# A change to a kernel

A Trainium2 kernel in raw Bass. Each change is traced through the code before it is run; then its result is given, and at the end why.

## The inputs

From the reference program:

~~~python
kernel_name = 'mk_gnn_resnorm_d2_gnn_r8_ac1039'
_drawn_inputs = setup_inputs
def setup_inputs(seed: int=0):
    np.random.seed(seed)
    _w = jnp.asarray
    def _rec_inputs():
        import jax
        import jax.numpy as jnp
        _gk = jax.random.key(seed)
        x = -0.0009044 + 1 * jax.random.normal(jax.random.fold_in(_gk, 1), (12500, 32), jnp.float32)
        src = jax.random.randint(jax.random.fold_in(_gk, 2), (400000,), 0, 12500, jnp.int32)
        dst = jax.random.randint(jax.random.fold_in(_gk, 3), (400000,), 0, 12500, jnp.int32)
        _o = jnp.argsort(dst, stable=True)
        src = src[_o]
        dst = dst[_o]
        edge_attr_32 = -9.77346e-05 + 0.999888 * jax.random.normal(jax.random.fold_in(_gk, 12), (400000, 32), jnp.float32)
        return (x, src, dst, edge_attr_32)
    x, src, dst, edge_attr_32 = _rec_inputs()
    def _L0_gnn_setup():
        import jax, jax.numpy as jnp
        import numpy as np
        N_NODES = 6250
        N_EDGES = 200000
        D_FEAT = 32
        key = jax.random.key(seed)
        k1, k2, k3, k4 = jax.random.split(key, 4)
        node_feat = jax.random.normal(k1, (N_NODES, D_FEAT), dtype=jnp.float32)
        edge_feat = jax.random.normal(k2, (N_EDGES, D_FEAT), dtype=jnp.float32)
        eps = jnp.zeros((1,), dtype=jnp.float32)
        src = jax.random.randint(k3, (N_EDGES,), 0, N_NODES, dtype=jnp.int64)
        dst = jax.random.randint(k4, (N_EDGES,), 0, N_NODES, dtype=jnp.int64)
        return {'node_feat': node_feat, 'edge_feat': edge_feat, 'eps': eps, 'src': src, 'dst': dst}
    _L0_gnn_all = _L0_gnn_setup()
    _L0_gnn_in = {k: v for k, v in _L0_gnn_all.items() if k in ('eps',)}
    del _L0_gnn_all
    def _L1_gnn_setup():
        import jax, jax.numpy as jnp
        import numpy as np
        N_NODES = 12500
        key = jax.random.key(seed)
        k1, k2, k3 = jax.random.split(key, 3)
        node_f = jax.random.normal(k1, (N_NODES, 32), dtype=jnp.float32)
        src = jax.random.randint(k2, (200000,), 0, N_NODES, dtype=jnp.int64)
        dst = jax.random.randint(k3, (200000,), 0, N_NODES, dtype=jnp.int64)
        return {'node_f': node_f, 'src': src, 'dst': dst}
    _L1_gnn_all = _L1_gnn_setup()
    _L1_gnn_in = {k: v for k, v in _L1_gnn_all.items() if k in ()}
    del _L1_gnn_all
    return {'x': x, 'src': src, 'dst': dst, 'edge_attr_32': edge_attr_32, 'L0_gnn_eps': _L0_gnn_in['eps']}
def setup_inputs(seed=0):
    import zlib
    import numpy as np
    out = dict(_drawn_inputs(seed))
    spreads = {}
    factors = {}
    for name, (base, spread) in spreads.items():
        noise = np.random.default_rng([zlib.crc32(name.encode()), seed]).standard_normal(out[name].shape)
        drawn = base * np.exp(spread * noise) if base else spread * noise
        out[name] = jnp.asarray(drawn.astype(out[name].dtype))
    for name, factor in factors.items():
        out[name] = (out[name] * factor).astype(out[name].dtype)
    return out
~~~

## The kernel

This version passes the check below. Parts that the changes do not touch are left out, as marked.

~~~python
import concourse.bass as bass
from concourse import mybir
from contextlib import ExitStack
F32, BF16, F16, I32, U32 = mybir.dt.float32, mybir.dt.bfloat16, mybir.dt.float16, mybir.dt.int32, mybir.dt.uint32
ALU = mybir.AluOpType
ACT = mybir.ActivationFunctionType
AX = mybir.AxisListType
P = 128
PARTS = 3
SPAN = 5
LN_EPS = 1e-5
ROUND = 12582912.0
def build(nc, x, src, dst, edge, eps, out, table, x1):
    N, D = x.shape
    E = src.shape[0]
    J = 25
    GE = P * J
    G = E // GE
    W = P
    X = 32
    L = X - 1
    WD = 108
    Y = 512 - WD
    YQ = Y // 4
    C = -(-N // P)
    DE = D + 1
    D3 = PARTS * D
    TAIL = N - (P - 1) * C
    JA = 13
    R = X + D3
    BANDS = [(0, P - 16), (P - 16, P - 1)]
    NC = G
    TP = 100
    JT = GE // TP
    KEYS = C * SPAN
    CH = 8
    CC, CS = C // 2, CH * SPAN
    HB = JT // CH - 1
    BT, LT = HB * CH, CH
    BP, CP, LP = BT // 2, CH // 2, LT // 2
    HT = [JT // 2, JT - JT // 2]
    HS = [n * SPAN for n in HT]
# ... lines 43 to 48 left out
    degree_d = nc.dram_tensor("degree_d", (L * Y,), F32, kind="Internal").ap()
    with ExitStack() as ctx:
        def allocators(stack):
            return (lambda name, shape, dt=F32: stack.enter_context(nc.sbuf_tensor(name, shape, dt)),
                    lambda name: stack.enter_context(nc.psum_tensor(name, [P, 512], F32)))
        sb, pb = allocators(ctx)
        def sem(name):
            return ctx.enter_context(nc.semaphore(name))
# ... lines 57 to 61 left out
        ident = sb("ident", [P, P])
# ... lines 63 to 69 left out
        eps_t = sb("eps_t", [P, 1])
        ln_eps = sb("ln_eps", [P, 1])
        acc = sb("acc", [DE, P * C + W])
        r_out = sb("r_out", [P, C])
        r_in = sb("r_in", [P, C])
        x_parts = sb("x_parts", [P, C, D3], BF16)
# ... lines 76 to 79 left out
        degree = sb("degree", [X, Y])
# ... lines 81 to 84 left out
        s_x = sem("s_x")
# ... lines 86 to 91 left out
        s_out = sem("s_out")
# ... lines 93 to 101 left out
        V, A, PE = Tally(s_v), Tally(s_a), Tally(s_pe)
# ... lines 103 to 111 left out
        def load_indices(sp, g, n, src_d, dst_d, base_d, s):
# ... lines 113 to 115 left out
            if base_d is not None:
                sp.dma_start(base_d, dst[bass.ds(e0, 1)].unsqueeze(0).to_broadcast([P, 1])).then_inc(s, 16)
# ... lines 118 to 121 left out
        def gathers(gp, j0, j1, nodes, rows_d, src_d, s):
            for j in range(j0, j1):
                gp.indirect_dma_start(
                    rows_d[:, j, :], None, nodes,
                    bass.IndirectOffsetOnAxis(ap=src_d[:, j:j + 1].bitcast(U32), axis=0),
                ).then_inc(s, 16)
        big = sb("big", [P, HB * C * CS])
        x_0 = big[:, 0:C * D].rearrange("p (c d) -> p c d", d=D)
        rstd = sb("rstd", [P, C])
        zeros = sb("zeros", [P, 1])
        scratch = x_parts[:, :, :].rearrange("p c d -> p (c d)")
        iota_i = scratch[:, 0:2 * P].bitcast(I32)
        keys_i = scratch[:, 3 * P:3 * P + 2 * KEYS].bitcast(I32)
        key_16 = scratch[:, 3 * P + 2 * KEYS:3 * P + 3 * KEYS].bitcast(F16)
        with nc.Block() as block:
            @block.gpsimd
            def _(gp):
                gp.iota(iota_i, [[1, P]], base=0, channel_multiplier=0).then_inc(s_const, 1)
                gp.iota(col_i[:, :], [[0, 1]], base=0, channel_multiplier=1).then_inc(s_const, 1)
                gp.iota(keys_i, [[1, KEYS]], base=0, channel_multiplier=0).then_inc(s_const, 1)
            @block.vector
            def _(ve):
                V(ve.memset(ones[:, :], 1.0))
                V(ve.memset(zeros[:, :], 0.0))
                n = V(ve.memset(fold_r[:, :], 0.0))
                ve.wait_ge(s_v, n)
                V(ve.memset(fold_r[0:1, D:DE], 1.0))
                V(ve.memset(ones_row[:, :], 1.0))
                V(ve.memset(ln_eps[:, :], LN_EPS))
                ve.wait_ge(s_const, 3)
                V(ve.tensor_copy(iota[:, :], iota_i))
                n = V(ve.tensor_copy(key_16, keys_i))
                ve.wait_ge(s_v, n)
                V(ve.tensor_copy(row_words, key_16.bitcast(F32)))
                V(ve.tensor_copy(col[:, :], col_i[:, :]))
                for q, m in enumerate((D, SPAN)):
                    n = V(ve.tensor_scalar(high[:, q:q + 1], col_i[:, :], 0.5 - m / 2, 1.0 / m, ALU.add, ALU.mult))
                ve.wait_ge(s_v, n)
                n = V(ve.tensor_scalar(high[:, :], high[:, :], ROUND, ROUND, ALU.add, ALU.subtract))
# ... lines 161 to 170 left out
        def load_counts(sp, slot, use, h):
            sp.dma_start(counts[:, slot, 0:HB, h * CC:(h + 1) * CC, :].rearrange("p q c d -> p q (c d)"),
                         stash[slot][bass.ds(use, 1), :, :, h, :].squeeze(0)).then_inc(l_load[slot][h], 16)
        def layer_0():
# ... lines 175 to 196 left out
            with ExitStack() as own:
# ... lines 198 to 311 left out
                def part(n, h):
                    j0, j1 = HALVES[h]
                    return msg[:, j0:j1, X + n * D:X + (n + 1) * D]
                def half(h):
                    return sum_ps[:, 0:HALVES[h][1] - HALVES[h][0], :]
                with nc.Block() as block:
# ... lines 318 to 325 left out
                        def chunk(g, k, q):
                            r = (k * HB + q) % 2
                            if not (isinstance(g, int) and g == 0 and q < 2):
                                ve.wait_ge(z_built[(q - 1) % HB * CP - 1], g if q < 2 else g + 1)
                            one_hot(ve, b_hot[:, r, :, :], hk_g[:, k, 0, q * CH:(q + 1) * CH, :], iota_ps)
                            one_hot(ve, key_hot[:, r, :, :], hk_g[:, k, 1, q * CH:(q + 1) * CH, :], iota_ps).then_inc(z_chunk[q], 1)
# ... lines 332 to 340 left out
                            def left(h):
                                ve.wait_ge(z_part0[h], g)
                                ve.scalar_tensor_tensor(half(h), half(h), 0.0, part(0, h), ALU.max, ALU.subtract).then_inc(z_left[h], 1)
                            def last_part(h):
                                ve.wait_ge(z_part1[h], g)
                                ve.tensor_tensor(part(2, h), half(h), part(1, h), ALU.subtract).then_inc(z_part2[h], 1)
# ... lines 347 to 456 left out
                        def step(g, slot, u):
                            if builds(g):
                                loaded(gp, z_in, z_in0, slot, u + 1, IN)
                                gp.sem_inc(s_mark, 1)
                                if not isinstance(g, int) or g >= 4:
                                    gp.wait_ge(z_sum[1], g - 3)
                                    gp.sem_inc(s_mark, 1)
                                if not isinstance(g, int) or g >= 2:
                                    gp.wait_ge(z_agg, g - 1)
                                    gp.sem_inc(s_mark, 1)
                                gathers(gp, 0, J, x[:, :], rows[:, slot, :, :], src_t[:, slot, :], z_rows[slot])
# ... lines 468 to 521 left out
                    def _(te):
                        te.wait_ge(s_v, n_const)
                        prepare_pe(te)
                        def step(g, slot, u):
# ... lines 526 to 529 left out
                            def sum_up(j0, j1):
# ... lines 531 to 538 left out
                                if j1 == J:
                                    last.then_inc(z_agg, 1)
# ... lines 541 to 544 left out
                            for n in range(BP):
# ... lines 546 to 554 left out
                                for b in range(2):
                                    t = n % CP * 2 + b
                                    last = te.matmul(built[n % 2][:, b, 0:KEYS], b_hot[:, r, t, :], key_hot[:, r, t, :], start=True, stop=True)
                                last.then_inc(z_built[n], 1)
# ... lines 559 to 561 left out
                        turns(te, step)
                general_sums(0, x[:, :], J, DE, (src_t, dst_t, rows, quot, hot[:, :, 0:W], agg_bank[:, 0:W]), edge_t, msg[:, :, X:R], msg[:, :, 0:1])
        n_first = n_keys = n_base = n_bad = n_ready = 0
        def layer_1():
# ... lines 566 to 572 stand in the diff
                        step(i * 2 + (2 + slot), slot, i + 1)
                for k in range(2 + 2 * pairs, last + 1):
                    step(k, k % 2, k // 2)
            def within(k, lo, hi):
                return not isinstance(k, int) or lo <= k <= hi
            with ExitStack() as own:
                sb, pb = allocators(own)
                src_t = sb("src_1", [P, 1, J1], I32)
                dst_t = sb("dst_1", [P, 1, J1], I32)
                rows = sb("rows_1", [P, 1, J1, D3], BF16)
                rel = sb("rel_1", [P, J1])
# ... lines 584 to 590 stand in the diff
                place_hot = sb("place_hot", [HS[0], 2, W], BF16)
                built = [own.enter_context(nc.psum_tensor(f"built_1{k}", [P, 2, 512], F32)) for k in range(2)]
                sums = [pb(f"applied{k}") for k in range(2)]
                applied = [bank[0:D3, 0:JT * SPAN] for bank in sums]
                agg = sums[0][0:D, 0:W]
                small = pb("small")
                slot_ps = small[0:HS[0], 0:2 * D].rearrange("s (h d) -> s h d", d=D)
                put = small[0:D, 2 * D:2 * D + W]
                l_keys = sem("l_keys")
                l_chunk = sem("l_chunk")
                l_part = sem("l_part")
                l_place = sem("l_place")
                l_moved = sem("l_moved")
                l_clear = sem("l_clear")
                l_root = sem("l_root")
                l_rin = sem("l_rin")
                l_built = sem("l_built")
                l_half = sem("l_half")
                l_slot = sem("l_slot")
# ... lines 610 to 615 stand in the diff
                        def step(k, slot, use):
                            if not within(k, 2, NC - 1):
                                return
# ... lines 619 to 625 stand in the diff
                        def chunk(k, slot):
                            ve.tensor_copy(hk_g[:, slot, :, :, :], hk_all[:, :, BT:JT, bass.ds(k, 1)].to_broadcast([TP, 2, LT, 2])).then_inc(l_keys, 1)
                            ve.wait_ge(l_keys, k + 1)
                            if within(k, 2, NC - 1):
                                ve.wait_ge(l_built, k * LP - LP)
# ... lines 631 to 638 stand in the diff
                                ve.wait_ge(l_slot, k - 1)
                                ve.tensor_copy(slots[:, :, 0, :], slot_ps).then_inc(l_part, 1)
                                ve.wait_ge(l_part, k * 3 - 5)
                                ve.tensor_tensor(slot_left[:, :, :], slot_ps, slots[:, :, 0, :], ALU.subtract).then_inc(l_part, 1)
# ... lines 643 to 645 left out
                                ve.tensor_tensor(slots[:, :, 2, :], slot_left[:, :, :], slots[:, :, 1, :], ALU.subtract).then_inc(l_place, 1)
                            if within(k, 0, NC - 2):
                                chunk(k + 1, 1 - slot)
                            if within(k, 2, NC + 1):
                                first = ve.value_load(first_i[0:1, bass.ds(k - 2, 1)], min_val=0, max_val=N - 1)
                                ve.wait_ge(l_put, k - 1)
                                if isinstance(k, int) and k == 2:
                                    ve.wait_ge(l_clear, 1)
                                ve.wait_ge(l_moved, k - 1)
                                window = acc[0:D, bass.ds(first, W)]
                                ve.tensor_tensor(window, window, put, ALU.add).then_inc(l_moved, 1)
                            if isinstance(k, int) and k == NC:
# ... lines 658 to 663 stand in the diff
                        def step(k, slot, use):
                            if isinstance(k, int) and k == NC:
                                sc.activation(r_in[:, :], r_in[:, :], ACT.Sqrt).then_inc(l_root, 1)
                            if within(k, 0, NC - 1):
                                for n in range(LP):
                                    d0 = n * 2 * SPAN
# ... lines 670 to 682 stand in the diff
                        def step(k, slot, use):
                            other = 1 - slot
                            building = within(k, 0, NC - 1)
                            applying = within(k, 1, NC)
                            placing = within(k, 2, NC + 1)
                            def build(n):
                                if not building:
                                    return
                                if n == 0:
                                    te.wait_ge(l_chunk, k + 1)
                                if not (isinstance(k, int) and k * LP + n < 2):
                                    te.wait_ge(l_counts, k * LP + (n - 1))
                                for b in range(2):
                                    t = 2 * n + b
                                    last = te.matmul(built[n % 2][:, b, 0:KEYS], hi_hot[:, slot, t, :], key_hot[:, slot, t, :], start=True, stop=True)
                                last.then_inc(l_built, 1)
                            def apply(c0, c1):
                                if not applying:
                                    return
                                if c0 == 0:
# ... lines 703 to 708 stand in the diff
                                    last = te.matmul(applied[slot].rearrange("m (q d) -> m q d", d=CS), x_parts[:, c, :],
                                                     counts[:, other, :, c, :], start=(c == 0), stop=(c == C - 1))
                                if c1 % CC == 0:
                                    last.then_inc(l_half, 1)
                            def fold_slots():
# ... lines 714 to 717 left out
                                for h in range(2):
                                    last = te.matmul(slot_ps[:, h, :], prod[:, h * HS[0]:h * HS[0] + HS[h]],
                                                     fold[:, :], start=True, stop=True)
                                last.then_inc(l_slot, 1)
                            def put_slots():
# ... lines 723 to 725 left out
                                for h in range(2):
                                    for m in range(PARTS):
                                        last = te.matmul(put, slots[:, h, m, :], place_hot[:, h, :], start=(h + m == 0), stop=(h + m == PARTS))
                                last.then_inc(l_put, 1)
                            apply(0, CC // 2)
# ... lines 731 to 733 left out
                            apply(CC // 2, CC)
                            build(2)
                            apply(CC, CC + CC // 2)
# ... lines 737 to 742 stand in the diff
            groups = E // (n * P)
            assert groups * n * P == E
            src_t, dst_t, rows, rel, dst_hot, agg = buffers
            v0 = V.n
# ... lines 747 to 750 left out
            with nc.Block() as block:
# ... lines 752 to 758 left out
                def _(sp):
                    if layer == 1:
                        sp.wait_ge(s_out, 32)
                    with when_lost(sp):
                        with sp.Fori(0, groups) as g:
                            sp.wait_ge(g_v, g * VT + 1)
                            load_indices(sp, g, n, src_t[:, 0, 0:n], dst_t[:, 0, 0:n], None, g_in)
                            if layer == 0:
                                load_edges(sp, g, edge_t[:, 0, :, :], g_in)
                @block.gpsimd
                def _(gp):
                    with when_lost(gp):
                        with gp.Fori(0, groups) as g:
                            gp.wait_ge(g_in, (g + 1) * IN)
                            gp.sem_inc(s_mark, 1)
                            gathers(gp, 0, n, nodes, rows[:, 0, :, :], src_t[:, 0, :], g_rows)
                @block.vector
                def _(ve):
                    with when_lost(ve):
                        ve.memset(acc[0:M, :], 0.0).then_inc(g_v, 1)
                        with ve.Fori(0, groups) as g:
# ... lines 780 to 789 left out
                            with ve.Fori(0, C) as w:
# ... lines 791 to 797 left out
                                ve.tensor_tensor(window, window, agg[0:M, :], ALU.add).then_inc(g_v, 1)
                if layer == 0:
                    @block.scalar
                    def _(sc):
                        with when_lost(sc):
                            with sc.Fori(0, groups) as g:
                                sc.wait_ge(g_v, g * VT + 3)
                                sc.activation(msg[:, :, 0:D], edge_t[:, 0, :, :], ACT.Relu).then_inc(g_a, 1)
                                sc.wait_ge(g_v, g * VT + 4)
                                sc.activation(msg[:, :, D:2 * D], edge_t[:, 0, :, :], ACT.Copy).then_inc(g_a, 1)
                @block.tensor
                def _(te):
                    with when_lost(te):
                        with te.Fori(0, groups) as g:
# ... lines 812 to 814 left out
                            with te.Fori(0, C) as w:
                                te.wait_ge(g_v, g * VT + w * 3 + (B + 2))
                                for j in range(n):
                                    for m in range(PARTS):
                                        part = (msg if layer == 0 else rows[:, 0, :, :])[:, j, m * D:(m + 1) * D]
                                        last = te.matmul(agg[0:D, :], part, dst_hot[:, j, :], start=(j + m == 0), stop=(j == n - 1 and m == PARTS - 1))
                                    if layer == 0:
                                        last = te.matmul(agg[D:DE, :], one[:, j, :], dst_hot[:, j, :], start=(j == 0), stop=(j == n - 1))
                                last.then_inc(g_pe, 1)
        TC = 14
        FR = [(c, min(TC, C - c)) for c in range(0, C, TC)]
        CUT = 4
# ... lines 827 to 979 stand in the diff
                x_n = x_0
                y = sb("y1", [P, C, D])
                sq = sb("sq1", [P, C, D])
                stat = sb("stat1", [P, C])
                var = sb("var1", [P, C])
                turn = [pb(f"turn1{k}") for k in range(4)]
# ... lines 986 to 994 left out
                with nc.Block() as block:
                    @block.tensor
                    def _(te):
                        for k, (c0, n) in enumerate(FR):
                            if k >= 4:
                                te.wait_ge(h_used, k - 3)
                            for t in range(n):
                                last = te.transpose(turn[k % 4][:, t * D:(t + 1) * D], acc[0:D, c0 + t:c0 + t + (P - 1) * C + 1:C], ident[0:D, 0:D])
                            last.then_inc(h_turn, 1)
                    @block.vector
                    def _(ve):
# ... lines 1006 to 1010 left out
                        def mean(h):
                            c0, c1 = PART[h]
                            ve.wait_ge(h_used, (CUT, len(FR))[h])
                            ve.tensor_tensor(y[:, c0:c1, :], y[:, c0:c1, :], x_n[:, c0:c1, :], ALU.add).then_inc(h_stat, 1)
                            ve.wait_ge(h_stat, 3 * h + 1)
                            ve.tensor_reduce(stat[:, c0:c1], y[:, c0:c1, :], AX.X, ALU.add).then_inc(h_stat, 1)
                            ve.wait_ge(h_stat, 3 * h + 2)
                            ve.tensor_scalar(stat[:, c0:c1], stat[:, c0:c1], 1.0 / D, None, ALU.mult).then_inc(h_stat, 1)
                        def centred(h):
                            c0, c1 = PART[h]
                            ve.wait_ge(h_stat, 3 * h + 3)
                            ve.tensor_tensor(y[:, c0:c1, :], y[:, c0:c1, :], wide(stat, c0, c1), ALU.subtract).then_inc(h_centred, 1)
                        def variance(h):
                            c0, c1 = PART[h]
                            ve.wait_ge(h_squares, h + 1)
                            ve.tensor_reduce(var[:, c0:c1], sq[:, c0:c1, :], AX.X, ALU.add).then_inc(h_var, 1)
# ... lines 1027 to 1046 left out
                    def _(sc):
                        for h, (c0, c1) in enumerate(PART):
                            sc.wait_ge(h_centred, h + 1)
                            sc.activation(sq[:, c0:c1, :], y[:, c0:c1, :], ACT.Square).then_inc(h_squares, 1)
                            sc.wait_ge(h_var, h + 1)
                            sc.activation(rstd[:, c0:c1], var[:, c0:c1], ACT.Sqrt, bias=ln_eps[:, 0:1], scale=1.0 / D).then_inc(h_dev, 1)
                    @block.sync
                    def _(sp):
                        stores = 0
                        for h, (c0, c1) in enumerate(PART):
                            sp.wait_ge(h_done, h + 1)
                            for p0, p1 in BANDS:
                                sp.dma_start(out[p0 * C:p1 * C, :].rearrange("(p c) d -> p (c d)", c=C)[:, c0 * D:c1 * D],
                                             x_n[p0:p1, c0:c1, :].rearrange("p c d -> p (c d)")).then_inc(s_out, 16)
                                stores += 1
                            if c0 < TAIL:
                                t1 = min(c1, TAIL)
                                sp.dma_start(out[(P - 1) * C + c0:(P - 1) * C + t1, :].rearrange("(p c) d -> p (c d)", p=1),
                                             x_n[P - 1:P, c0:t1, :].rearrange("p c d -> p (c d)")).then_inc(s_out, 16)
                                stores += 1
                        sp.wait_ge(s_out, 32 + 16 * stores)
# ... lines 1068 to 1075 stand in the diff
def kernel(**inputs):
    import numpy as _np
    import concourse.bacc as _bacc
# ... lines 1079 to 1089 left out
    table = nc.dram_tensor("table", (padded, PARTS * d), _mybir.dt.bfloat16, kind="Internal").ap()
# ... lines 1091 to 1094 left out
~~~

## The check

Each version is built for the chip and then run in the instruction-level simulator with its race detector on. The run must end, and the outputs must be finite and agree with the reference within bounds. A version can fail by a data race, a semaphore race, a deadlock, NaN or inf, wrong values, a read of memory that it has not written, or a refusal by the build. The simulator fills memory that was never written with NaN and refuses most reads of bytes that still belong to an earlier tile. The race detector takes semaphore waits and drains, with what follows from them, as order. Queue order serves between TensorE's matmuls and transposes, except in the row-tile case below; on another engine it does not order a compute instruction's write after an earlier compute instruction's read, whatever the distance. It also counts as data races, when nothing orders them, two engines on one PSUM bank and 32-partition quadrant, reads included; two matmuls from different row tiles of one tiling mode into one bank and quadrant; and two Pool instructions in which different Q7 cores both read or both write the same 16 partitions, the cores being counted from each operand's start partition. A wait on an engine's compute instruction covers its earlier compute instructions. Most reads of SBUF or PSUM bytes last written under another tensor's name are refused, padding included.

## Change 1, to the kernel above

~~~diff
--- before.py
+++ after.py
@@ -566,7 +566,6 @@
             LAST = NC + 1
             pairs = NC // 2 - 1
             def each(engine, step, last):
-                step(0, 0, 0)
                 step(1, 1, 0)
                 with engine.Fori(0, pairs) as i:
                     for slot in range(2):
@@ -584,7 +583,7 @@
                 dst_hot = sb("dst_hot_1", [P, J1, W], BF16)
                 hk_g = sb("hk_g1", [TP, 2, 2, LT, 2], F16)
                 hi_hot = sb("hi_hot_1", [TP, 2, LT, P], BF16)
-                key_hot = big[0:TP, C * D:C * D + LT * KEYS].bitcast(BF16).rearrange("p (s t m) -> p s t m", s=2, t=LT)
+                key_hot = big[0:TP, 2 * C * D:2 * C * D + LT * KEYS].bitcast(BF16).rearrange("p (s t m) -> p s t m", s=2, t=LT)
                 prod = sb("prod", [D3, JT * SPAN])
                 slots = sb("slots", [HS[0], 2, PARTS, D], BF16)
                 slot_left = sb("slot_left", [HS[0], 2, D])
@@ -610,6 +609,170 @@
                 l_put = sem("l_put")
                 l_counts = sem("l_counts")
                 l_prod = sem("l_prod")
+                y = x_0
+                sq = big[:, C * D:2 * C * D].rearrange("p (c d) -> p c d", d=D)
+                stat = sb("stat0", [P, C])
+                var = sb("var0", [P, C])
+                scale = sb("scale0", [P, C])
+                turn = [sums[0], sums[1], small]
+                degree_ps = built[1][:, 1, :]
+                degree_t = sb("degree_t", [YQ, 4, X])
+                f_turn = sem("f_turn")
+                f_used = sem("f_used")
+                f_eps = sem("f_eps")
+                f_count = sem("f_count")
+                f_turned = sem("f_turned")
+                f_degree_d = sem("f_degree_d")
+                f_degree = sem("f_degree")
+                f_root = sem("f_root")
+                f_stat = sem("f_stat")
+                f_centred = sem("f_centred")
+                f_squares = sem("f_squares")
+                f_var = sem("f_var")
+                f_dev = sem("f_dev")
+                f_scale = sem("f_scale")
+                f_left = sem("f_left")
+                f_part = sem("f_part")
+                f_table = sem("f_table")
+                def part_of(h, n):
+                    c0, c1 = PART[h]
+                    return x_parts[:, c0:c1, n * D:(n + 1) * D]
+                def build_first(te, n):
+                    if n >= 2:
+                        te.wait_ge(l_counts, n - 1)
+                    for b in range(2):
+                        t = 2 * n + b
+                        last = te.matmul(built[n % 2][:, b, 0:KEYS], hi_hot[:, 0, t, :], key_hot[:, 0, t, :], start=True, stop=True)
+                    last.then_inc(l_built, 1)
+                def copy_first(sc, n):
+                    d0 = n * 2 * SPAN
+                    sc.wait_ge(l_built, n + 1)
+                    sc.activation(counts[:, 0, HB, :, d0:d0 + 2 * SPAN].rearrange("p c (b d) -> p b c d", b=2),
+                                  built[n % 2][:, :, 0:KEYS].rearrange("p b (c d) -> p b c d", d=SPAN), ACT.Copy).then_inc(l_counts, 1)
+                def normalize_pe(te):
+                    for q in range(4):
+                        last = te.transpose(degree_ps[0:YQ, q * X:(q + 1) * X], degree[:, q * YQ:(q + 1) * YQ], ident[0:X, 0:X])
+                    last.then_inc(f_count, 1)
+                    for k, (c0, n) in enumerate(FR):
+                        if k >= 3:
+                            te.wait_ge(f_used, k - 2)
+                        for t in range(n):
+                            last = te.transpose(turn[k % 3][:, t * DE:(t + 1) * DE], acc[:, c0 + t:c0 + t + (P - 1) * C + 1:C], ident[0:DE, 0:DE])
+                        last.then_inc(f_turn, 1)
+                        if 3 <= k < 3 + LP:
+                            if k == 3:
+                                te.wait_ge(l_chunk, 1)
+                                te.wait_ge(f_turned, 2)
+                            build_first(te, k - 3)
+                    te.wait_ge(f_used, len(FR))
+                def normalize_dve(ve, chunk):
+                    def sums(k):
+                        c0, n = FR[k]
+                        bank = turn[k % 3][:, 0:n * DE].rearrange("p (t m) -> p t m", m=DE)
+                        ve.wait_ge(f_turn, k + 1)
+                        ve.scalar_tensor_tensor(y[:, c0:c0 + n, :], x_0[:, c0:c0 + n, :], eps_t[:, 0:1], bank[:, :, 0:D], ALU.mult, ALU.add)
+                        ve.tensor_scalar(r_in[:, c0:c0 + n], bank[:, :, D], 1.0, None, ALU.max).then_inc(f_used, 1)
+                    def mean(h):
+                        c0, c1 = PART[h]
+                        ve.wait_ge(f_used, (CUT, len(FR))[h])
+                        ve.tensor_reduce(stat[:, c0:c1], y[:, c0:c1, :], AX.X, ALU.add).then_inc(f_stat, 1)
+                        ve.wait_ge(f_stat, 2 * h + 1)
+                        ve.tensor_scalar(stat[:, c0:c1], stat[:, c0:c1], 1.0 / D, None, ALU.mult).then_inc(f_stat, 1)
+                    def centred(h):
+                        c0, c1 = PART[h]
+                        ve.wait_ge(f_stat, 2 * h + 2)
+                        ve.tensor_tensor(y[:, c0:c1, :], y[:, c0:c1, :], wide(stat, c0, c1), ALU.subtract).then_inc(f_centred, 1)
+                    def variance(h):
+                        c0, c1 = PART[h]
+                        ve.wait_ge(f_squares, h + 1)
+                        ve.tensor_reduce(var[:, c0:c1], sq[:, c0:c1, :], AX.X, ALU.add).then_inc(f_var, 1)
+                    def scaled(h):
+                        c0, c1 = PART[h]
+                        ve.wait_ge(f_dev, h + 1)
+                        ve.reciprocal(rstd[:, c0:c1], rstd[:, c0:c1]).then_inc(f_scale, 1)
+                        ve.wait_ge(f_scale, 2 * h + 2)
+                        ve.tensor_tensor(scale[:, c0:c1], rstd[:, c0:c1], r_out[:, c0:c1], ALU.mult).then_inc(f_scale, 1)
+                        ve.wait_ge(f_scale, 2 * h + 3)
+                        ve.tensor_tensor(sq[:, c0:c1, :], y[:, c0:c1, :], wide(scale, c0, c1), ALU.mult).then_inc(f_left, 1)
+                    def left(h, after_left, after_part):
+                        c0, c1 = PART[h]
+                        ve.wait_ge(f_left, after_left)
+                        ve.wait_ge(f_part, after_part)
+                        ve.tensor_tensor(sq[:, c0:c1, :], sq[:, c0:c1, :], part_of(h, 0), ALU.subtract).then_inc(f_left, 1)
+                    def last_part(h, after_left, after_part):
+                        c0, c1 = PART[h]
+                        ve.wait_ge(f_left, after_left)
+                        ve.wait_ge(f_part, after_part)
+                        ve.tensor_tensor(part_of(h, 2), sq[:, c0:c1, :], part_of(h, 1), ALU.subtract).then_inc(f_table, 1)
+                    ve.memset(r_out[:, :], 1.0).then_inc(f_turned, 1)
+                    chunk(0, 0)
+                    ve.wait_ge(f_count, 1)
+                    ve.tensor_copy(degree_t[:, :, :], degree_ps[0:YQ, 0:4 * X].rearrange("p (q m) -> p q m", m=X)).then_inc(f_turned, 1)
+                    ve.wait_ge(s_x, 64)
+                    ve.tensor_scalar(eps_t[:, :], eps_t[:, :], 2.0, None, ALU.add).then_inc(f_eps, 1)
+                    ve.wait_ge(f_eps, 1)
+                    for k in range(CUT):
+                        sums(k)
+                    mean(0)
+                    sums(CUT)
+                    centred(0)
+                    ve.wait_ge(f_degree_d, 48)
+                    ve.tensor_scalar(r_out[:, :], r_out[:, :], 1.0, None, ALU.max).then_inc(f_degree, 1)
+                    for k in range(CUT + 1, len(FR)):
+                        sums(k)
+                    mean(1)
+                    variance(0)
+                    ve.wait_ge(f_root, 1)
+                    ve.reciprocal(r_out[:, :], r_out[:, :]).then_inc(f_scale, 1)
+                    centred(1)
+                    scaled(0)
+                    variance(1)
+                    left(0, 1, 1)
+                    scaled(1)
+                    last_part(0, 2, 2)
+                    left(1, 3, 3)
+                    chunk(1, 1)
+                    last_part(1, 4, 4)
+                def normalize_act(sc):
+                    def squares(h):
+                        c0, c1 = PART[h]
+                        sc.wait_ge(f_centred, h + 1)
+                        sc.activation(sq[:, c0:c1, :], y[:, c0:c1, :], ACT.Square).then_inc(f_squares, 1)
+                    def deviation(h):
+                        c0, c1 = PART[h]
+                        sc.wait_ge(f_var, h + 1)
+                        sc.activation(rstd[:, c0:c1], var[:, c0:c1], ACT.Sqrt, bias=ln_eps[:, 0:1], scale=1.0 / D).then_inc(f_dev, 1)
+                    def part(h, n, after_left):
+                        c0, c1 = PART[h]
+                        sc.wait_ge(f_left, after_left)
+                        sc.activation(part_of(h, n), sq[:, c0:c1, :], ACT.Copy).then_inc(f_part, 1)
+                    copy_first(sc, 0)
+                    copy_first(sc, 1)
+                    squares(0)
+                    copy_first(sc, 2)
+                    copy_first(sc, 3)
+                    sc.wait_ge(f_degree, 1)
+                    sc.activation(r_out[:, :], r_out[:, :], ACT.Sqrt).then_inc(f_root, 1)
+                    deviation(0)
+                    squares(1)
+                    part(0, 0, 1)
+                    deviation(1)
+                    part(0, 1, 2)
+                    part(1, 0, 3)
+                    part(1, 1, 4)
+                def normalize_sp(sp):
+                    sp.wait_ge(f_turned, 2)
+                    sp.dma_start(degree_d.rearrange("(q p l) -> p q l", q=4, l=L), degree_t[:, :, 1:X]).then_inc(f_degree_d, 16)
+                    sp.wait_ge(f_degree_d, 16)
+                    sp.dma_start(r_out[0:P - 1, :], degree_d[0:(P - 1) * C].rearrange("(p c) -> p c", c=C)).then_inc(f_degree_d, 16)
+                    sp.dma_start(r_out[P - 1:P, 0:TAIL], degree_d[(P - 1) * C:N].rearrange("(p c) -> p c", p=1)).then_inc(f_degree_d, 16)
+                    for k in range(2):
+                        for h in range(2):
+                            load_counts(sp, k, 0, h)
+                    for h, (c0, c1) in enumerate(PART):
+                        sp.wait_ge(f_table, h + 1)
+                        sp.dma_start(table.rearrange("(p c) d -> p (c d)", c=C)[:, c0 * D3:c1 * D3],
+                                     x_parts[:, c0:c1, :].rearrange("p c d -> p (c d)")).then_inc(s_out, 16)
                 with nc.Block() as block:
                     @block.sync
                     def _(sp):
@@ -619,7 +782,12 @@
                             for h in range(2):
                                 sp.wait_ge(l_half, k * 2 + (h - 3))
                                 load_counts(sp, slot, use, h)
+                        normalize_sp(sp)
                         each(sp, step, NC - 1)
+                    @block.gpsimd
+                    def _(gp):
+                        gp.wait_ge(f_turn, len(FR))
+                        gp.memset(acc[0:D, :], 0.0).then_inc(l_clear, 1)
                     @block.vector
                     def _(ve):
                         ve.sem_inc(l_moved, 1)
@@ -631,8 +799,6 @@
                             one_hot(ve, hi_hot[:, slot, :, :], hk_g[:, slot, 0, :, :], iota_ps)
                             one_hot(ve, key_hot[:, slot, :, :], hk_g[:, slot, 1, :, :], iota_ps).then_inc(l_chunk, 1)
                         def step(k, slot, use):
-                            if isinstance(k, int) and k == 0:
-                                chunk(0, 0)
                             if within(k, 2, NC + 1):
                                 for h in range(2):
                                     ve.tensor_scalar(place_hot[0:HS[h], h, :], iota[0:HS[h], :], place[0:HS[h], h, bass.ds(k - 2, 1)], None, ALU.is_equal)
@@ -658,6 +824,7 @@
                                 ve.tensor_tensor(x_0[:, :, :], x_0[:, :, :], wide(rstd, 0, C), ALU.mult).then_inc(l_rin, 1)
                                 ve.wait_ge(l_root, 1)
                                 ve.reciprocal(r_in[:, :], r_in[:, :]).then_inc(l_rin, 1)
+                        normalize_dve(ve, chunk)
                         each(ve, step, LAST)
                     @block.scalar
                     def _(sc):
@@ -670,13 +837,12 @@
                                     sc.wait_ge(l_built, k * LP + (n + 1))
                                     sc.activation(counts[:, slot, HB, :, d0:d0 + 2 * SPAN].rearrange("p c (b d) -> p b c d", b=2),
                                                   built[n % 2][:, :, 0:KEYS].rearrange("p b (c d) -> p b c d", d=SPAN), ACT.Copy).then_inc(l_counts, 1)
-                            if isinstance(k, int) and k == 0:
-                                sc.activation(acc[0:D, :], zeros[0:D, 0:1].to_broadcast([D, P * C + W]), ACT.Copy).then_inc(l_clear, 1)
                             if within(k, 1, NC):
                                 sc.wait_ge(l_half, k * 2)
                                 if within(k, 2, NC):
                                     sc.wait_ge(l_slot, k - 1)
                                 sc.activation(prod[:, :], applied[slot], ACT.Copy).then_inc(l_prod, 1)
+                        normalize_act(sc)
                         each(sc, step, LAST)
                     @block.tensor
                     def _(te):
@@ -703,6 +869,8 @@
                                     te.wait_ge(l_counts, k * LP)
                                     if within(k, 3, NC):
                                         te.wait_ge(l_prod, k - 2)
+                                if isinstance(k, int) and k == 1 and c0 in (0, CC):
+                                    te.wait_ge(f_table, 1 + c0 // CC)
                                 if c0 in (0, CC):
                                     te.wait_ge(l_load[other][c0 // CC], (use + slot) * 16)
                                 for c in range(c0, c1):
@@ -737,6 +905,7 @@
                             build(3)
                             put_slots()
                             apply(CC + CC // 2, C)
+                        normalize_pe(te)
                         each(te, step, LAST)
                 general_sums(1, table[:, :], J1, D, (src_t, dst_t, rows, rel, dst_hot, agg), None, None, None)
         def general_sums(layer, nodes, n, M, buffers, edge_t, msg, one):
@@ -827,153 +996,6 @@
         PART = [(0, CUT * TC), (CUT * TC, C)]
         def wide(ap, c0, c1):
             return ap[:, c0:c1].unsqueeze(2).to_broadcast([P, c1 - c0, D])
-        def finish_0():
-            with ExitStack() as own:
-                sb, pb = allocators(own)
-                y = x_0
-                sq = big[:, C * D:2 * C * D].rearrange("p (c d) -> p c d", d=D)
-                stat = sb("stat0", [P, C])
-                var = sb("var0", [P, C])
-                scale = sb("scale0", [P, C])
-                turn = [pb(f"turn0{k}") for k in range(4)]
-                degree_t = sb("degree_t", [YQ, 4, X])
-                f_turn = sem("f_turn")
-                f_used = sem("f_used")
-                f_eps = sem("f_eps")
-                f_count = sem("f_count")
-                f_turned = sem("f_turned")
-                f_degree_d = sem("f_degree_d")
-                f_degree = sem("f_degree")
-                f_root = sem("f_root")
-                f_stat = sem("f_stat")
-                f_centred = sem("f_centred")
-                f_squares = sem("f_squares")
-                f_var = sem("f_var")
-                f_dev = sem("f_dev")
-                f_scale = sem("f_scale")
-                f_left = sem("f_left")
-                f_part = sem("f_part")
-                f_table = sem("f_table")
-                def part_of(h, n):
-                    c0, c1 = PART[h]
-                    return x_parts[:, c0:c1, n * D:(n + 1) * D]
-                with nc.Block() as block:
-                    @block.tensor
-                    def _(te):
-                        for q in range(4):
-                            last = te.transpose(fold_bank[0:YQ, q * X:(q + 1) * X], degree[:, q * YQ:(q + 1) * YQ], ident[0:X, 0:X])
-                        last.then_inc(f_count, 1)
-                        for k, (c0, n) in enumerate(FR):
-                            if k >= 4:
-                                te.wait_ge(f_used, k - 3)
-                            for t in range(n):
-                                last = te.transpose(turn[k % 4][:, t * DE:(t + 1) * DE], acc[:, c0 + t:c0 + t + (P - 1) * C + 1:C], ident[0:DE, 0:DE])
-                            last.then_inc(f_turn, 1)
-                    @block.vector
-                    def _(ve):
-                        def sums(k):
-                            c0, n = FR[k]
-                            bank = turn[k % 4][:, 0:n * DE].rearrange("p (t m) -> p t m", m=DE)
-                            ve.wait_ge(f_turn, k + 1)
-                            ve.scalar_tensor_tensor(y[:, c0:c0 + n, :], x_0[:, c0:c0 + n, :], eps_t[:, 0:1], bank[:, :, 0:D], ALU.mult, ALU.add)
-                            ve.tensor_scalar(r_in[:, c0:c0 + n], bank[:, :, D], 1.0, None, ALU.max).then_inc(f_used, 1)
-                        def mean(h):
-                            c0, c1 = PART[h]
-                            ve.wait_ge(f_used, (CUT, len(FR))[h])
-                            ve.tensor_reduce(stat[:, c0:c1], y[:, c0:c1, :], AX.X, ALU.add).then_inc(f_stat, 1)
-                            ve.wait_ge(f_stat, 2 * h + 1)
-                            ve.tensor_scalar(stat[:, c0:c1], stat[:, c0:c1], 1.0 / D, None, ALU.mult).then_inc(f_stat, 1)
-                        def centred(h):
-                            c0, c1 = PART[h]
-                            ve.wait_ge(f_stat, 2 * h + 2)
-                            ve.tensor_tensor(y[:, c0:c1, :], y[:, c0:c1, :], wide(stat, c0, c1), ALU.subtract).then_inc(f_centred, 1)
-                        def variance(h):
-                            c0, c1 = PART[h]
-                            ve.wait_ge(f_squares, h + 1)
-                            ve.tensor_reduce(var[:, c0:c1], sq[:, c0:c1, :], AX.X, ALU.add).then_inc(f_var, 1)
-                        def scaled(h):
-                            c0, c1 = PART[h]
-                            ve.wait_ge(f_dev, h + 1)
-                            ve.reciprocal(rstd[:, c0:c1], rstd[:, c0:c1]).then_inc(f_scale, 1)
-                            ve.wait_ge(f_scale, 2 * h + 2)
-                            ve.tensor_tensor(scale[:, c0:c1], rstd[:, c0:c1], r_out[:, c0:c1], ALU.mult).then_inc(f_scale, 1)
-                            ve.wait_ge(f_scale, 2 * h + 3)
-                            ve.tensor_tensor(sq[:, c0:c1, :], y[:, c0:c1, :], wide(scale, c0, c1), ALU.mult).then_inc(f_left, 1)
-                        def left(h, after_left, after_part):
-                            c0, c1 = PART[h]
-                            ve.wait_ge(f_left, after_left)
-                            ve.wait_ge(f_part, after_part)
-                            ve.tensor_tensor(sq[:, c0:c1, :], sq[:, c0:c1, :], part_of(h, 0), ALU.subtract).then_inc(f_left, 1)
-                        def last_part(h, after_left, after_part):
-                            c0, c1 = PART[h]
-                            ve.wait_ge(f_left, after_left)
-                            ve.wait_ge(f_part, after_part)
-                            ve.tensor_tensor(part_of(h, 2), sq[:, c0:c1, :], part_of(h, 1), ALU.subtract).then_inc(f_table, 1)
-                        ve.memset(r_out[:, :], 1.0).then_inc(f_turned, 1)
-                        ve.wait_ge(f_count, 1)
-                        ve.tensor_copy(degree_t[:, :, :], fold_bank[0:YQ, 0:4 * X].rearrange("p (q m) -> p q m", m=X)).then_inc(f_turned, 1)
-                        ve.wait_ge(s_x, 64)
-                        ve.tensor_scalar(eps_t[:, :], eps_t[:, :], 2.0, None, ALU.add).then_inc(f_eps, 1)
-                        ve.wait_ge(f_eps, 1)
-                        for k in range(CUT):
-                            sums(k)
-                        mean(0)
-                        sums(CUT)
-                        centred(0)
-                        ve.wait_ge(f_degree_d, 48)
-                        ve.tensor_scalar(r_out[:, :], r_out[:, :], 1.0, None, ALU.max).then_inc(f_degree, 1)
-                        for k in range(CUT + 1, len(FR)):
-                            sums(k)
-                        mean(1)
-                        variance(0)
-                        ve.wait_ge(f_root, 1)
-                        ve.reciprocal(r_out[:, :], r_out[:, :]).then_inc(f_scale, 1)
-                        centred(1)
-                        scaled(0)
-                        variance(1)
-                        left(0, 1, 1)
-                        scaled(1)
-                        last_part(0, 2, 2)
-                        left(1, 3, 3)
-                        last_part(1, 4, 4)
-                    @block.scalar
-                    def _(sc):
-                        def squares(h):
-                            c0, c1 = PART[h]
-                            sc.wait_ge(f_centred, h + 1)
-                            sc.activation(sq[:, c0:c1, :], y[:, c0:c1, :], ACT.Square).then_inc(f_squares, 1)
-                        def deviation(h):
-                            c0, c1 = PART[h]
-                            sc.wait_ge(f_var, h + 1)
-                            sc.activation(rstd[:, c0:c1], var[:, c0:c1], ACT.Sqrt, bias=ln_eps[:, 0:1], scale=1.0 / D).then_inc(f_dev, 1)
-                        def part(h, n, after_left):
-                            c0, c1 = PART[h]
-                            sc.wait_ge(f_left, after_left)
-                            sc.activation(part_of(h, n), sq[:, c0:c1, :], ACT.Copy).then_inc(f_part, 1)
-                        squares(0)
-                        sc.wait_ge(f_degree, 1)
-                        sc.activation(r_out[:, :], r_out[:, :], ACT.Sqrt).then_inc(f_root, 1)
-                        deviation(0)
-                        squares(1)
-                        part(0, 0, 1)
-                        deviation(1)
-                        part(0, 1, 2)
-                        part(1, 0, 3)
-                        part(1, 1, 4)
-                    @block.sync
-                    def _(sp):
-                        sp.wait_ge(f_turned, 2)
-                        sp.dma_start(degree_d.rearrange("(q p l) -> p q l", q=4, l=L), degree_t[:, :, 1:X]).then_inc(f_degree_d, 16)
-                        sp.wait_ge(f_degree_d, 16)
-                        sp.dma_start(r_out[0:P - 1, :], degree_d[0:(P - 1) * C].rearrange("(p c) -> p c", c=C)).then_inc(f_degree_d, 16)
-                        sp.dma_start(r_out[P - 1:P, 0:TAIL], degree_d[(P - 1) * C:N].rearrange("(p c) -> p c", p=1)).then_inc(f_degree_d, 16)
-                        for k in range(2):
-                            for h in range(2):
-                                load_counts(sp, k, 0, h)
-                        for h, (c0, c1) in enumerate(PART):
-                            sp.wait_ge(f_table, h + 1)
-                            sp.dma_start(table.rearrange("(p c) d -> p (c d)", c=C)[:, c0 * D3:c1 * D3],
-                                         x_parts[:, c0:c1, :].rearrange("p c d -> p (c d)")).then_inc(s_out, 16)
         def finish_1():
             with ExitStack() as own:
                 sb, pb = allocators(own)
@@ -1068,8 +1090,7 @@
         with ExitStack() as later:
             with nc.psum_tensor("fold_bank", [P, 512], F32) as fold_bank:
                 layer_0()
-                counts = later.enter_context(nc.sbuf_tensor("counts", [P, 2, HB + 1, C, CS], BF16))
-                finish_0()
+            counts = later.enter_context(nc.sbuf_tensor("counts", [P, 2, HB + 1, C, CS], BF16))
             layer_1()
         finish_1()
 _INS = ['x', 'src', 'dst', 'edge_attr_32', 'L0_gnn_eps']
~~~

### Trace

1. Diff hunks in order.
- `each`: the peeled `step(0, 0, 0)` goes; `step(1, 1, 0)` stays.
- `key_hot` in `big` moves from float offset C*D to 2*C*D.
- `finish_0` moves into `layer_1` as `normalize_*`. `turn` becomes three banks (`sums[0]`, `sums[1]`, `small`), `degree_ps` becomes `built[1][:, 1, :]`, and the `f_*` semaphores move with it.
- A new gpsimd block does `gp.memset(acc[0:D, :], 0.0).then_inc(l_clear, 1)` after `f_turn`.
- Step-0 work moves: `chunk(0, 0)` and `chunk(1, 1)` to `normalize_dve`, the builds to `build_first`, the copies to `copy_first`. ScalarE's clearing of `acc` goes.
- TensorE gains a wait on `f_table` at k == 1.
- `finish_0` is removed, and `counts` is allocated after `fold_bank` closes.

2. Sizes. C=98, D=32, NC=125, KEYS=490, LT=8, LP=4. `big` has 3·98·40=11760 floats. `x_0` is 0..3136, `sq` 3136..6272, `key_hot` 6272..10192. Does `key_hot`, now live during the normalization, overlap `sq`? The new offset separates them, and the end is within 11760. PSUM needs 4+2+1=7 banks for `layer_1`, as before, with no banks left to `finish_0`. SBUF growth inside `layer_1` is 3·392+512 bytes; the total cannot be formed.

3. Does the PE/DVE/ACT start-up deadlock? FR has 7 pieces of 14, CUT=4. TensorE does the degree transposes (`f_count` 1), then k=0,1,2 freely. k=3 waits for `f_used` 1, then `l_chunk` 1 and `f_turned` 2; VectorE supplies both before `sums(0)`. `build_first(2)` at k=5 waits for `l_counts` 1, and `build_first(3)` at k=6 for `l_counts` 2. ScalarE's first two copies need only `l_built` 1 and 2, from k=3 and 4, before it blocks in `squares(0)`. `sums(6)` needs `f_turn` 7, which is incremented before `build_first(3)`. The chain runs to its end.

4. Bank sharing. `turn[0]` is rewritten at k=3 after `f_used` 1 and at k=6 after `f_used` 4, so `sums(0)` and `sums(3)` have finished reading. `degree_ps` is read by VectorE's copy, and `built[1]` is next written by `build_first(1)`, after `te.wait_ge(f_turned, 2)`. `te.wait_ge(f_used, len(FR))` precedes every apply into `sums` and every use of `small`. These waits also order the writes with K=32, K=33 and K=100.

5. Handover to step 1. `build(0)` at k=1 waits for `l_counts` 3 and `l_chunk` 2, and four copies plus two chunks supply those. `apply(0, 24)` waits for `l_counts` 4 and `f_table` 1, which covers columns 0..55; the second half waits for `f_table` 2. Because `step(1, 1, 0)` passes an int, the test `k == 1` is live. The `l_load` waits ask for 16, and `normalize_sp` loads the counts before it waits for `f_table`.

6. VectorE state across the lost block boundary. Is `x_0`, rewritten at k == NC, ordered behind `centred(1)`? ScalarE's `squares(1)` waited for `f_centred` 2 and VectorE waited for `f_squares` 2, so yes. `r_in` at ScalarE's k == NC follows `f_used` 7 through TensorE's wait and `l_half`. In `scaled`, `f_scale` runs 1, 2, 3, 4, 5 and matches its waits. `hk_g` slot 0, rewritten by `chunk(2)` at k=1, follows the `l_keys` 2 wait, which covers the `one_hot` reads of chunk 0.

7. The clearing of `acc`: the start. `gp.wait_ge(f_turn, len(FR))` waits for 7, so all transposes have read `acc`. GpSimd writes SBUF only, which is legal. The front is ordered.

8. The clearing of `acc`: the consumer. The printed wait is `if isinstance(k, int) and k == 2: ve.wait_ge(l_clear, 1)`, ahead of `ve.tensor_tensor(window, window, put, ALU.add)`. With which kind of k is step 2 run? `each` calls `step(1, 1, 0)`, then `step(i*2 + (2 + slot), slot, i + 1)` inside `engine.Fori(0, pairs)`, with pairs = 125//2−1 = 61. That loop covers k=2..123, and its k is an expression in the loop register, as `within` also provides for. The Python tail is `range(124, 127)`. No call passes the int 2, so this wait is never emitted.

9. Was it emitted before? The same `each` gave the same answer, yet the order held by another road. ScalarE issued the clearing at k == 0, ahead of its `prod` copies that increment `l_prod`. A wait on a later ScalarE instruction covers earlier ones, so an `l_prod` wait on TensorE, then `l_put`, then VectorE's `ve.wait_ge(l_put, k - 1)` carried the clearing along. The TensorE line for k=2 is in the left-out fold lines.

10. Does any such road start at GpSimd now? Its block holds one wait and one memset, and its only increment is `l_clear`. The waits ahead of the first window add are `l_put`, `l_moved`, `l_slot`, `l_part`, `l_built` and the `f_*` ones; none is incremented by GpSimd. The Trainium skill's overview states that the engines run in parallel and synchronize only through semaphores. The left-out lines 643–645, 714–717 and 723–725 could hold another `l_clear` wait; none is printed, and the dead one is where it would belong.

11. Extent. The memset writes partitions 0..31 over all 12672 columns; the window is 128 columns of the same partitions, read and written. The overlap is certain for any `first`. In time the memset would probably end long before k=2, so the values could come out right, but nothing orders the accesses.

12. Weighing. The schedule, banks, `big` layout and table handover close on printed waits. What remains is `acc`: moving the clearing to GpSimd removed the implicit order through ScalarE, and the only printed `l_clear` wait sits behind a test that no call meets. The forecast is a data race between `gp.memset(acc[0:D, :], 0.0)` and VectorE's first window add.

Verdict before the run: it fails with a data race (chance of passing: 8 in 100).

### Result

The version failed with a data race.

~~~text
RaceCondition: Single-core race (core 0)
READ(acc) without proper synchronization with prior op WRITE(acc) which is Pool instruction #3136, but this READ is only synchronized with Pool instructions through #3135.
Prior Instruction I-4266 :  PL Memset wait:S[f_turn]>=7 out=[dt.float32@acc_set:[[12672, 32], [1, 12672]]] mode=Const constant=0  update:S[l_clear]++1
Current Instruction I-4425 : DVE TensorTensor out=[dt.float32@acc_set:R[DVE_tmp_4428][[12672, 32], [1, 128]]] in=[dt.float32@acc_set:R[DVE_tmp_4428][[12672, 32], [1, 128]], dt.float32@small_set+64:[[512, 32], [1, 128]]] op=AluOpType.add  update:S[l_moved]++1
~~~

## Trying a fix

Steps 8 to 10 found this: Pool #3136 (I-4266) is the memset that increments `l_clear`; I-4425 is the window add reading `acc`, synchronized only through #3135. The repair needs an emitted VectorE wait for `l_clear` 1 before `each`.

~~~diff
--- before.py
+++ after.py
@@ -816,6 +816,4 @@
                                 first = ve.value_load(first_i[0:1, bass.ds(k - 2, 1)], min_val=0, max_val=N - 1)
                                 ve.wait_ge(l_put, k - 1)
-                                if isinstance(k, int) and k == 2:
-                                    ve.wait_ge(l_clear, 1)
                                 ve.wait_ge(l_moved, k - 1)
                                 window = acc[0:D, bass.ds(first, W)]
@@ -826,4 +824,5 @@
                                 ve.reciprocal(r_in[:, :], r_in[:, :]).then_inc(l_rin, 1)
                         normalize_dve(ve, chunk)
+                        ve.wait_ge(l_clear, 1)
                         each(ve, step, LAST)
                     @block.scalar
~~~

VectorE now waits for the memset's only increment before any window add, and later adds follow in its program. The memset needs just `f_turn` 7, whose last `f_used` requirement VectorE meets inside `normalize_dve`, so no circular wait arises. No memory or semaphore is added. The remaining risk is a second race, hidden by the first, in the moved normalization or in left-out lines; the printed waits show none, so a pass is likely. Chance of passing: 86 in 100.

The patched version passed the check.

The run confirms that the emitted `ve.wait_ge(l_clear, 1)` orders the clearing; the patched version was not run on a chip. The patch cures the fault and keeps the clearing on GpSimd. It gives up a possible overlap of the memset with VectorE's step 1, such as `chunk(2, 0)`. An unconditional wait inside `if within(k, 2, NC + 1):` would be another place, so the repair did not need the wait before `each`, as the try says; it needs the memset ordered before the first window add. Removing the dead test was not tested alone.

## Why change 1 failed

The version before the change was ordered by the check's rule that a wait on an engine's compute instruction covers its earlier compute instructions. Before the change, ScalarE's copies after the clearing incremented `l_counts`; TensorE's `build(2)` waited on it before `put_slots`, and `l_put` carried that to VectorE. The overview page says engines synchronize only through semaphores, and unsynced access to the same memory is a real hazard. A chip could add to uncleared sums or lose some (not run).

The trace in hindsight. The forecast before the run was right. Step 8 decided it, and the patched version, whose wait is really emitted, passed.

Step 10 is false in its list: "The waits ahead of the first window add are `l_put`, `l_moved`, `l_slot`, `l_part`, `l_built` and the `f_*` ones". `chunk` also waits for `l_keys`, and `normalize_dve` for `s_x`. The message still confirms the conclusion.

Step 4 says too much with "every use of `small`": as `turn[2]` that bank is written at k = 2 and k = 5, before `te.wait_ge(f_used, len(FR))`. The sentence holds for its later uses as `slot_ps` and `put`, and the bank order stands.

Step 9 rested on a left-out `l_prod` line for k = 2; the printed `l_counts` wait in `build(2)` gives the road without it. Step 10's doubt about left-out lines is settled: none orders the pair. Step 11's timing is a guess.

To carry over. When an initialization moves to another engine, check that a wait that orders it before the first use is really emitted; where the wait stands behind a test, do so by listing which calls pass a Python int and which a loop register. Check too whether the old order came instead from later instructions on the old engine.
